# Order of the state-update and score matmul groups within a tensor-engine attention step

A Trainium2 kernel in raw Bass, reviewed for correctness before it was run.

## The reference

~~~python
import numpy as np
import jax
import jax.numpy as jnp
def _softmax(x, axis=-1):
    return jax.nn.softmax(x, axis=axis)
def _gelu(x):
    return jax.nn.gelu(x, approximate=True)
def _silu(x):
    return jax.nn.silu(x)
def _sigmoid(x):
    return jax.nn.sigmoid(x)
def _layernorm(x, axis=-1, eps=1e-05):
    m = jnp.mean(x, axis=axis, keepdims=True)
    v = jnp.var(x, axis=axis, keepdims=True)
    return (x - m) / jnp.sqrt(v + eps)
def _scatter_add(tgt, idx, src, axis=0):
    return tgt.at[idx].add(src)
def _segment_sum(src, seg, n):
    return jax.ops.segment_sum(src, seg, n)
kernel_name = 'mk_prb_d1_jaxref_r8_a6505d'
def setup_inputs(seed: int=0):
    np.random.seed(seed)
    _w = jnp.asarray
    def _L0_attn_setup():
        import jax, jax.numpy as jnp
        import numpy as np
        B, N, D, H, C = (4, 1024, 128, 16, 128)
        HD = D // H
        THRESHOLD = 0.99
        def _chunk_scan(qc, kc, vc, lf):
            mask = jnp.tril(jnp.ones((C, C), bool))
            def step(S, inputs):
                qb, kb, vb, lb = inputs
                o_inter = jnp.einsum('bhid,bhde->bhie', qb * jnp.exp(lb)[..., None], S)
                A = jnp.einsum('bhid,bhjd->bhij', qb, kb)
                diff = jnp.where(mask, lb[..., :, None] - lb[..., None, :], -jnp.inf)
                A = A * jnp.exp(diff)
                o_intra = jnp.einsum('bhij,bhjd->bhid', A, vb)
                tot = lb[..., -1]
                kd = kb * jnp.exp(tot[..., None, None] - lb[..., None])
                S_new = jnp.exp(tot)[..., None, None] * S + jnp.einsum('bhjd,bhje->bhde', kd, vb)
                return (S_new, o_inter + o_intra)
            S0 = jnp.zeros((qc.shape[1], H, HD, HD), qc.dtype)
            _, o = jax.lax.scan(step, S0, (qc, kc, vc, lf))
            return o
        key = jax.random.key(seed)
        ks = jax.random.split(key, 6)
        std = 0.02
        return {'x': jax.random.normal(ks[0], (B, N, D), jnp.float32), 'Wq': jax.random.normal(ks[1], (D, D), jnp.float32) * std, 'Wk': jax.random.normal(ks[2], (D, D), jnp.float32) * std, 'Wv': jax.random.normal(ks[3], (D, D), jnp.float32) * std, 'Wo': jax.random.normal(ks[4], (D, D), jnp.float32) * std, 'Wf': jax.random.normal(ks[5], (H, D), jnp.float32) * std, 'delta': jnp.full((H,), float(np.log(THRESHOLD / (1.0 - THRESHOLD))), jnp.float32), 'norm_weight': jnp.ones((D,), jnp.float32)}
    _L0_attn_in = _L0_attn_setup()
    def _L0_ffn_setup():
        import jax, jax.numpy as jnp
        import numpy as np
        NUM_EXPERTS = 8
        TOP_K = 2
        FIXED_IDX = 0
        D_MODEL = 128
        D_FF = 512
        B, S = (4, 256)
        def _route(flat_x, Wr):
            logits = flat_x @ Wr.T
            probs = jax.nn.softmax(logits.astype(jnp.float32), axis=-1).astype(flat_x.dtype)
            fixed_probs = probs[:, FIXED_IDX:FIXED_IDX + 1]
            remaining = probs[:, 1:]
            other_probs, other_local = jax.lax.top_k(remaining, TOP_K - 1)
            other_idx = other_local + 1
            topk_idx = jnp.concatenate([jnp.full((flat_x.shape[0], 1), FIXED_IDX, dtype=jnp.int32), other_idx], axis=1)
            topk_probs = jnp.concatenate([fixed_probs, other_probs], axis=1)
            topk_probs = topk_probs / jnp.clip(topk_probs.sum(axis=-1, keepdims=True), 1e-09)
            gates = jnp.sum(jax.nn.one_hot(topk_idx, NUM_EXPERTS, dtype=topk_probs.dtype) * topk_probs[..., None], axis=1)
            return gates
        key = jax.random.key(seed)
        ks = jax.random.split(key, 5)
        scale_r = 1.0 / np.sqrt(D_MODEL)
        return {'x': jax.random.normal(ks[0], (B, S, D_MODEL), dtype=jnp.float32), 'Wr': jax.random.normal(ks[1], (NUM_EXPERTS, D_MODEL), dtype=jnp.float32) * scale_r, 'W1': jax.random.normal(ks[2], (NUM_EXPERTS, D_FF, D_MODEL), dtype=jnp.float32) * scale_r, 'W2': jax.random.normal(ks[3], (NUM_EXPERTS, D_MODEL, D_FF), dtype=jnp.float32) * (1.0 / np.sqrt(D_FF)), 'W3': jax.random.normal(ks[4], (NUM_EXPERTS, D_FF, D_MODEL), dtype=jnp.float32) * scale_r}
    _L0_ffn_in = _L0_ffn_setup()
    _d = {'L0_attn_x': _L0_attn_in['x'], 'L0_attn_Wq': _L0_attn_in['Wq'], 'L0_attn_Wk': _L0_attn_in['Wk'], 'L0_attn_Wv': _L0_attn_in['Wv'], 'L0_attn_Wo': _L0_attn_in['Wo'], 'L0_attn_Wf': _L0_attn_in['Wf'], 'L0_attn_delta': _L0_attn_in['delta'], 'L0_attn_norm_weight': _L0_attn_in['norm_weight'], 'L0_ffn_Wr': _L0_ffn_in['Wr'], 'L0_ffn_W1': _L0_ffn_in['W1'], 'L0_ffn_W2': _L0_ffn_in['W2'], 'L0_ffn_W3': _L0_ffn_in['W3']}
    _x0 = _d['L0_attn_x']
    _d['L0_attn_x'] = jax.random.normal(jax.random.fold_in(jax.random.key(seed), 1), (2, 2048, 128), dtype=_x0.dtype)
    del _x0
    return _d
def reference(L0_attn_x, L0_attn_Wq, L0_attn_Wk, L0_attn_Wv, L0_attn_Wo, L0_attn_Wf, L0_attn_delta, L0_attn_norm_weight, L0_ffn_Wr, L0_ffn_W1, L0_ffn_W2, L0_ffn_W3):
    def _L0_attn_ref(x, Wq, Wk, Wv, Wo, Wf, delta, norm_weight):
        import jax, jax.numpy as jnp
        import numpy as np
        B, N, D, H, C = (4, 1024, 128, 16, 128)
        HD = D // H
        THRESHOLD = 0.99
        def _chunk_scan(qc, kc, vc, lf):
            mask = jnp.tril(jnp.ones((C, C), bool))
            def step(S, inputs):
                qb, kb, vb, lb = inputs
                o_inter = jnp.einsum('bhid,bhde->bhie', qb * jnp.exp(lb)[..., None], S)
                A = jnp.einsum('bhid,bhjd->bhij', qb, kb)
                diff = jnp.where(mask, lb[..., :, None] - lb[..., None, :], -jnp.inf)
                A = A * jnp.exp(diff)
                o_intra = jnp.einsum('bhij,bhjd->bhid', A, vb)
                tot = lb[..., -1]
                kd = kb * jnp.exp(tot[..., None, None] - lb[..., None])
                S_new = jnp.exp(tot)[..., None, None] * S + jnp.einsum('bhjd,bhje->bhde', kd, vb)
                return (S_new, o_inter + o_intra)
            S0 = jnp.zeros((qc.shape[1], H, HD, HD), qc.dtype)
            _, o = jax.lax.scan(step, S0, (qc, kc, vc, lf))
            return o
        b, n, d = x.shape
        q = jax.nn.silu(x @ Wq.T)
        k = jax.nn.silu(x @ Wk.T)
        v = x @ Wv.T
        log_f = jax.nn.log_sigmoid(x @ Wf.T + delta)
        nc = n // C
        def to_chunks(t):
            return t.reshape(b, nc, C, H, HD).transpose(1, 0, 3, 2, 4)
        qc, kc, vc = map(to_chunks, (q, k, v))
        lf = jnp.cumsum(log_f.reshape(b, nc, C, H).transpose(1, 0, 3, 2), axis=-1)
        o = _chunk_scan(qc, kc, vc, lf)
        o = o.transpose(1, 0, 3, 2, 4).reshape(b, n, d)
        o = o * jax.lax.rsqrt(jnp.mean(o * o, axis=-1, keepdims=True) + 1e-06) * norm_weight
        return o @ Wo.T
    def _L0_ffn_ref(x, Wr, W1, W2, W3):
        import jax, jax.numpy as jnp
        import numpy as np
        NUM_EXPERTS = 8
        TOP_K = 2
        FIXED_IDX = 0
        D_MODEL = 128
        D_FF = 512
        B, S = (4, 256)
        def _route(flat_x, Wr):
            logits = flat_x @ Wr.T
            probs = jax.nn.softmax(logits.astype(jnp.float32), axis=-1).astype(flat_x.dtype)
            fixed_probs = probs[:, FIXED_IDX:FIXED_IDX + 1]
            remaining = probs[:, 1:]
            other_probs, other_local = jax.lax.top_k(remaining, TOP_K - 1)
            other_idx = other_local + 1
            topk_idx = jnp.concatenate([jnp.full((flat_x.shape[0], 1), FIXED_IDX, dtype=jnp.int32), other_idx], axis=1)
            topk_probs = jnp.concatenate([fixed_probs, other_probs], axis=1)
            topk_probs = topk_probs / jnp.clip(topk_probs.sum(axis=-1, keepdims=True), 1e-09)
            gates = jnp.sum(jax.nn.one_hot(topk_idx, NUM_EXPERTS, dtype=topk_probs.dtype) * topk_probs[..., None], axis=1)
            return gates
        batch, seq, d_model = x.shape
        flat_x = x.reshape(batch * seq, d_model)
        gates = _route(flat_x, Wr)
        out = jnp.zeros_like(flat_x)
        for e in range(NUM_EXPERTS):
            h = jax.nn.silu(flat_x @ W1[e].T) * (flat_x @ W3[e].T)
            out = out + gates[:, e:e + 1] * (h @ W2[e].T)
        return out.reshape(batch, seq, d_model)
    x = L0_attn_x
    xn = _layernorm(x, axis=-1)
    x = x + _L0_attn_ref(xn, L0_attn_Wq, L0_attn_Wk, L0_attn_Wv, L0_attn_Wo, L0_attn_Wf, L0_attn_delta, L0_attn_norm_weight) + _L0_ffn_ref(xn, L0_ffn_Wr, L0_ffn_W1, L0_ffn_W2, L0_ffn_W3)
    return x
_drawn_inputs = setup_inputs
def setup_inputs(seed=0):
    import zlib
    import numpy as np
    out = dict(_drawn_inputs(seed))
    spreads = {'L0_attn_delta': (4.595119953155518, 0.2), 'L0_attn_norm_weight': (1.0, 0.2)}
    factors = {'L0_attn_Wf': 8.0}
    for name, (base, spread) in spreads.items():
        noise = np.random.default_rng([zlib.crc32(name.encode()), seed]).standard_normal(out[name].shape)
        drawn = base * np.exp(spread * noise) if base else spread * noise
        out[name] = jnp.asarray(drawn.astype(out[name].dtype))
    for name, factor in factors.items():
        out[name] = (out[name] * factor).astype(out[name].dtype)
    return out
~~~

## The kernel before

This version passed the check below.

Parts that the change does not touch are left out, as marked.

~~~python
from contextlib import ExitStack
import numpy as np
import concourse.bass as bass
from concourse import mybir
F32 = mybir.dt.float32
F16 = mybir.dt.float16
BF16 = mybir.dt.bfloat16
I32 = mybir.dt.int32
ALU = mybir.AluOpType
ACT = mybir.ActivationFunctionType
AX_X = mybir.AxisListType.X
P = 128
BATCH, SEQ, D = 2, 2048, 128
TOK = BATCH * SEQ
NCH = TOK // P
CPB = NCH // BATCH
H, HD = 16, 8
SUB = 64
NS = P // SUB
E, FF = 8, 512
FB = FF // P
R = E - 1
GRP = 4
NGRP = NCH // GRP
BW = 2 * P
BT = BW // P
N0 = TOK // BW
NBLK = N0 + R - 1
NTILE = NBLK * BT
ROW = D + 2
LN_EPS, RMS_EPS = 1e-5, 1e-6
WS = 64.0
HQ, QR = 4, P // 4
BIG = -1.0e30
DROWS = 3 * H + 3 * NS + SUB
NLB, NSEL = 3 * H, 3 * NS
CG = P // H
COLS = {}
_at = 0
for _name, _n in [("ident", P), ("hmask", H), ("hsel", HQ),
                  ("rank", P), ("ones", P), ("cum", P), ("suffix", P), ("expand", P), ("cmask", CG),
                  ("scan0", R * NCH), ("one7", R), ("order", R), ("fill", NCH), ("blk", NBLK)]:
    COLS[_name] = (_at, _at + _n)
    _at += _n
NCONST = _at
NKEPT = COLS["hsel"][1]
def head_of(row):
    return HQ * (row // QR) + row % HQ
def constants():
    k = np.arange(P)[:, None]
    m = np.arange(P)[None, :]
    same = (k // SUB) == (m // SUB)
    c = np.zeros((P, NCONST), np.float32)
    def put(name, v):
# ... lines 55 to 68 left out
    put("hmask", head_of(k) == np.arange(H)[None])
    put("hsel", k % HQ == np.arange(HQ)[None])
    return c
def decay_constants():
    j = np.arange(P)
    left = np.zeros((NSEL + SUB, P), np.float32)
    for p in range(3):
        for s in range(NS):
            left[s * 3 + p] = (j // SUB == s)
    left[NSEL:] = (np.arange(SUB)[:, None] == (j % SUB)[None])
    right = np.zeros((DROWS, H, SUB), np.float32)
    for p in range(3):
        for h in range(H):
            right[p * H + h, h] = -1
    right[NLB + NSEL:] = np.where(np.arange(SUB)[None, None, :] < np.arange(SUB)[:, None, None], BIG, 0)
    def bits(a):
        return (np.ascontiguousarray(a).view(np.uint32) >> 16).astype(np.uint16)
    return bits(left), bits(right.reshape(DROWS, H * SUB))
def build(nc, x, wqkv, wo, wrf, delta, nw, w13, w2, const, dleft, dright, out,
          k_scr, lb_scr, xsort):
    dleft, dright = dleft.bitcast(BF16), dright.bitcast(BF16)
    with ExitStack() as ctx:
        def sb(name, shape, dt=F32):
            return ctx.enter_context(nc.sbuf_tensor(name, shape, dt))
        def sem(name):
            return ctx.enter_context(nc.semaphore(name))
# ... lines 95 to 126 left out
        PS = ctx.enter_context(nc.psum_tensor("PS", [P, 8, 512], F32))
# ... lines 128 to 136 left out
        sdec = sb("sdec", [P, NCH, H])
        dec = sb("dec", [P, NCH * NS])
        small = sb("small", [P, 12, NCH])
        gate_sb = sb("gate_sb", [P, NTILE])
# ... lines 141 to 155 left out
        Z = Region("Z", 48)
# ... lines 157 to 183 left out
        C = Region("C", 42)
        xnT = C.take([P, 2, GRP * P])
        zero = C.take([P, NTILE, ROW])
        C.again()
        pbuf = C.take([P, 2, H * SUB])
        C.again()
        kT = C.take([P, 4, GRP * P])
        qblk = C.take([P, 2, HQ, P])
        k_now = C.take([P, 2, P])
        vblk = C.take([P, 2, HQ, HQ * (QR + HD)])
        kd = C.take([P, 2, D])
        q_dec = C.take([P, 2, P])
        ebuf = C.take([P, 2, H * SUB // 2])
        assert C.at <= 1024 + NTILE * ROW
        C.again(1024 + NTILE * ROW)
        lbS = C.take([P, 3, NCH // CG * P], BF16)
        lbT = C.take([P, NCH // CG * P])
        lb_sb = C.take([P, NCH * H])
        tot = C.take([P, NCH * NS])
        sel = C.take([P, CG, P])
        late = C.at
        C.again(1024 + NTILE * ROW)
        state = C.take([P, 2, NS, D])
        um = C.take([P, 2, NS, D])
        squares = C.take([P, 2, D])
        oT = C.take([P, 2, D])
# ... lines 210 to 216 left out
        ysb = ffn[:, 3072:3072 + 2 * BT * D].rearrange("p (u t d) -> p u t d", u=2, t=BT)
        def v_of(rows_, b):
            return vblk[rows_, b].rearrange("p q (h y) -> p q h y", y=QR + HD)[:, :, :, 0:HD]
        dL = sb("dL", [DROWS, NCH, P], BF16)
        dR = sb("dR", [DROWS, 2, H * SUB], BF16)
        class Sems(dict):
            def __missing__(self, name):
                self[name] = sem(name)
                return self[name]
        S = Sems()
        NCONSTDMA = 4
        NLBDMA = 3
# ... lines 229 to 233 left out
        EARLY = 16
        block = ctx.enter_context(nc.Block())
        @block.sync
        def _(sp):
# ... lines 238 to 253 left out
            for b in range(2):
                sp.dma_start(dR[0:NLB, b, :], dright[0:NLB, :]).then_inc(S["dstat_in"], 16)
                sp.dma_start(dR[NLB + NSEL:DROWS, b, :], dright[NLB + NSEL:DROWS, :]).then_inc(S["dstat_in"], 16)
            sp.dma_start(dL[NLB:DROWS, :, :], dleft.unsqueeze(1).broadcast_to([NSEL + SUB, NCH, P])
                         ).then_inc(S["dstat_in"], 16)
            load_w(1)
# ... lines 260 to 267 left out
            def load_exponents(cs, b):
                for s in range(NS):
                    sp.dma_start(dR[NLB + 3 * s:NLB + 3 * s + 3, b, :].rearrange("p (h i) -> p h i", i=SUB),
                                 lb_scr[:, bass.ds(cs, 1), :, s * SUB:(s + 1) * SUB].rearrange("p o h i -> p (o h) i")
                                 ).then_inc(S[f"dr_in{b}"], 16)
            def store_exponents():
# ... lines 274 to 326 left out
        def _(pool):
# ... lines 328 to 369 left out
            for n in range(NCH):
                b, c = n % 2, chunk(n // 2, n % 2)
                wait(pool, S["pe_a"], n - 1)
                pool.tensor_tensor(qblk[:, b], qT[:, c * P:(c + 1) * P].unsqueeze(1).broadcast_to([P, HQ, P]),
                                   cc("hsel").unsqueeze(2).broadcast_to([P, HQ, P]), ALU.mult).then_inc(S["pool_qb"], 1)
                wait(pool, S["pe_u"], n - 1)
                pool.tensor_tensor(kd[:, b, :].rearrange("p (q d h) -> p q d h", q=HQ, h=HQ),
                                   k2[:, c, :].rearrange("p (q d h) -> p q d h", q=HQ, h=HQ),
                                   sdec[:, c, :].rearrange("p (q h) -> p q h", h=HQ).unsqueeze(2)
                                   .broadcast_to([P, HQ, HD, HQ]), ALU.mult).then_inc(S["pool_kd"], 1)
                wait(pool, S["pe_av"], n - 1)
                pool.tensor_copy(v_of(slice(0, P), b), v_sb[:, c, :].rearrange("p (q h e) -> p q h e", q=HQ, h=HQ)
                                 ).then_inc(S["pool_v"], 1)
                wait(pool, S["pe_i"], n - 1)
                pool.tensor_tensor(q_dec[:, b, :], qT[:, c * P:(c + 1) * P], elbT[:, c, :], ALU.mult
# ... lines 385 to 407 left out
        def _(act):
# ... lines 409 to 412 left out
            def deviation(g):
                gs = slice(g * GRP, (g + 1) * GRP)
                act.wait_ge(S["ln_aggr"], g + 1)
                act.activation(sdv[:, gs], mean_var[:, g % 2, :, 1], ACT.Sqrt, bias=eps_ln).then_inc(S["ln_sd"], 1)
# ... lines 417 to 447 left out
            act.wait_ge(S["tot_ps"], 1)
            act.activation(dec[:], PS[:, 1, 0:NCH * NS], ACT.Exp).then_inc(S["decays"], 1)
            of_sum = elbT[:].rearrange("p (g c) t -> p c g t", c=CG)
            for k in range(CG):
# ... lines 452 to 475 left out
            def attend(i):
                for b in range(2):
# ... lines 478 to 485 left out
                    if has(2):
                        act.wait_ge(S["pe_av"], n - 1)
                        wait(act, S["pe_w"], n - 3)
                        act.activation(oT[:, b, :].rearrange("p (s i) -> p s i", s=NS), PS[:, 5:7, 0:SUB], ACT.Copy
                                       ).then_inc(S["act_ot"], 1)
                    if has(0):
                        decays(0)
                    if has(2):
                        act.wait_ge(S["act_ot"], n - 1)
                        wait(act, S["pe_ss"], n - 3)
                        act.activation(squares[:, b, :], oT[:, b, :], ACT.Square).then_inc(S["act_sq"], 1)
# ... lines 497 to 548 left out
        def _(dve):
# ... lines 550 to 558 left out
            def statistics(g):
# ... lines 560 to 562 left out
                for j in range(GRP):
                    last = dve.bn_stats(stats[:, u, j, :], x_sb[:, g * GRP + j, :])
                last.then_inc(S["ln_stats"], 1)
                dve.wait_ge(S["ln_stats"], g + 1)
                wait(dve, S["xn_ready"], g - 1)
                wait(dve, S["ln_sd"], g - 1)
                for j in range(GRP):
                    last = dve.bn_aggr(mean_var[:, u, j, :], stats[:, u, j, :])
                last.then_inc(S["ln_aggr"], 1)
            def low_w(e):
                dve.wait_ge(S["w_hi"], e + 1)
# ... lines 574 to 576 left out
            for g in range(NGRP):
                u = g % 2
                gs = slice(g * GRP, (g + 1) * GRP)
                if g + 1 < NGRP:
                    statistics(g + 1)
# ... lines 582 to 584 left out
                for j in range(GRP):
                    c = g * GRP + j
                    last = dve.tensor_scalar(rows[:, c, 0:D], x_sb[:, c, :], mean_var[:, u, j, 0:1], rstd[:, c:c + 1],
                                             ALU.subtract, ALU.mult)
                last.then_inc(S["xn_ready"], 1)
                if g > 0:
                    low_w(g - 1)
# ... lines 592 to 621 left out
            dve.wait_ge(S["lbT_sb"], 1)
            dve.tensor_tensor(tot.rearrange("p (g c s) -> p g c s", c=CG, s=NS),
                              lbT.rearrange("p (g s i) -> p g s i", s=NS, i=SUB)[:, :, :, SUB - 1].unsqueeze(2)
                              .broadcast_to([P, NCH // CG, CG, NS]),
                              cc("cmask").unsqueeze(1).unsqueeze(3).broadcast_to([P, NCH // CG, CG, NS]),
                              ALU.mult).then_inc(S["tot_in"], 1)
            dve.wait_ge(S["rank_ps"], 1)
# ... lines 629 to 638 left out
                                          ALU.mult, ALU.add), "router")
            link(dve.tensor_tensor(eq, rank_ps, off.rearrange("p e c -> p c e"), ALU.add), "router")
            link(dve.tensor_tensor(eq, eq, oh, ALU.mult), "router")
            link(dve.tensor_reduce(slot, eq, AX_X, ALU.add), "router")
            dve.tensor_copy(slot_i[:], slot).then_inc(S["slots"], 1)
            link(dve.tensor_tensor(bcmp, cc("blk")[0:1].unsqueeze(2).broadcast_to([1, NBLK, R - 1]),
                                   nblk[0:1, 1, 0:R - 1].unsqueeze(1).broadcast_to([1, NBLK, R - 1]), ALU.is_ge), "router")
            link(dve.tensor_reduce(bsum, bcmp, AX_X, ALU.add), "router")
            dve.tensor_scalar(expert[:], bsum, 1.0, None, ALU.add).then_inc(S["blocks_known"], 1)
            dve.wait_ge(S["w_lo"], E)
            dve.wait_ge(S["slots"], 1)
            dve.wait_ge(S["blocks_known"], 1)
            dve.wait_ge(S["xl_ready"], NGRP)
            dve.wait_ge(S["init_out"], 16)
            def values(i):
                for v in range(4):
                    g, u = 4 * i + v, v % 2
                    dve.wait_ge(S["kv_ps"], g + 1)
                    dve.tensor_scalar(v_sb[:, bass.ds(g * GRP, GRP), :].rearrange("p c d -> p (c d)"),
                                      PS[:, 4 * u + 3, :], 1.0 / WS, None, ALU.mult).then_inc(S["v_ready"], 1)
            loop(dve, NGRP // 4, values)
            dve.wait_ge(S["lb_moved"], 16 * NLBDMA)
            dve.wait_ge(S["decays"], 2)
            dve.wait_ge(S["elbT"], CG)
            dve.wait_ge(S["gates"], 2)
            link(dve.memset(state[:, :, 0, :], 0.0), "state_zero")
            for v in range(4):
                dve.wait_ge(S[f"k_out{v}"], 16 * (NGRP // 4))
            def attend(i):
                for b in range(2):
                    n, c = 2 * i + b, chunk(i, b)
                    known = isinstance(n, int)
                    def has(k):
                        return not known or 0 <= n - k < NCH
                    def scores(half):
                        dve.wait_ge(S["act_e"], 2 * n + half + 1)
                        dve.wait_ge(S["pe_a"], n + 1)
                        wait(dve, S["pe_av"], n - 1)
                        dve.tensor_tensor(pbuf[:, b, half * 512:(half + 1) * 512].rearrange("p (q x) -> p q x", q=2),
                                          ebuf[:, half, :].rearrange("p (q x) -> p q x", q=2),
                                          PS[:, 1 + 2 * half:3 + 2 * half, 0:HQ * SUB], ALU.mult
                                          ).then_inc(S["dve_p"], 1)
                    if has(0):
                        dve.wait_ge(S["pe_u"], n + 1)
                        wait(dve, S["dve_s0"], n - 1)
                        dve.tensor_tensor(um[:, b].rearrange("p s (h e) -> p s h e", e=HD),
                                          PS[:, 5:7, P:2 * P].rearrange("p s (h e) -> p s h e", e=HD),
                                          cc("hmask").unsqueeze(1).unsqueeze(3).broadcast_to([P, NS, H, HD]),
                                          ALU.mult).then_inc(S["dve_um"], 1)
                        scores(0)
                        scores(1)
                        dve.wait_ge(S["dve_um"], n + 1)
                        wait(dve, S["pe_i"], n - 1)
                        dve.scalar_tensor_tensor(state[:, b, 1, :], state[:, b, 0, :], dec[:, bass.ds(c * NS, 1)],
                                                 um[:, b, 0, :], ALU.mult, ALU.add).then_inc(S["dve_s1"], 1)
                    if has(1):
                        u, cu = 1 - b, chunk(i, b, 1)
                        dve.wait_ge(S["pe_i"], n)
                        dve.wait_ge(S["dve_s1"], n)
                        dve.scalar_tensor_tensor(state[:, u, 0, :], state[:, u, 1, :], dec[:, bass.ds(cu * NS + 1, 1)],
                                                 um[:, u, 1, :], ALU.mult, ALU.add).then_inc(S["dve_s0"], 1)
            loop(dve, CPB, attend, peel=2)
            def sorted_lo(n, u, turn):
                dve.wait_ge(S[f"xrow_in{u}"], 16 * turn + 16)
                dve.tensor_copy(gate_sb[:, bass.ds(n * BT, BT)], xrow[:, u, :, D + 1])
                dve.tensor_copy(ids[:, bass.ds(n * BT, BT)], xrow[:, u, :, D].bitcast(I32)).then_inc(S["id_copied"], 1)
                dve.wait_ge(S["xs_hi"], n + 1)
                if not (isinstance(n, int) and n < 2):
                    dve.wait_ge(S["f_b"], 2 * (N0 + n) - 2)
                dve.tensor_tensor(xsl[:, u, :], PS[:, u, 0:BW], xsh[:, u, :], ALU.subtract).then_inc(S["xs_lo"], 1)
            def hidden(n, u):
                wait(dve, S["f_y"], n - 1)
                for half in range(2):
                    dve.wait_ge(S["f_silu"], 2 * n + half + 1)
                    dve.wait_ge(S["f_b"], 2 * n + half + 1)
                    dve.tensor_tensor(hid[:, u, 2 * half:2 * half + 2, :].rearrange("p f t -> p (f t)"),
                                      silu[:, half, :], PS[:, 3 + 4 * half, :], ALU.mult).then_inc(S["f_h"], 1)
            def add_first(n, u):
                dve.wait_ge(S["f_y"], n + 1)
                for t in range(BT):
                    cx = bass.ds(n * BT + t, 1)
                    dve.wait_ge(S["x_done"], n * BT + t + 1)
                    x_rows = x_sb[:, cx, :].rearrange("p o d -> p (o d)")
                    dve.scalar_tensor_tensor(x_rows, PS[:, 4 + u, t * D:(t + 1) * D], g0[:, cx], x_rows,
                                             ALU.mult, ALU.add).then_inc(S["dve_y"], 1)
            def first_expert(i):
                for v in range(2):
                    n, u = 2 * i + 1 + v, (1 + v) % 2
                    hidden(n, u)
                    add_first(n - 1, 1 - u)
            def routed(i):
                for v in range(2):
                    n, u = 2 * i + 1 + v, (1 + v) % 2
                    sorted_lo(n + 1, 1 - u, i + 1)
                    hidden(N0 + n, u)
            dve.wait_ge(S["pool_qd"], NCH)
            hidden(0, 0)
            loop(dve, N0 // 2 - 1, first_expert)
            sorted_lo(0, 0, 0)
            hidden(N0 - 1, 1)
            add_first(N0 - 2, 0)
            sorted_lo(1, 1, 0)
            hidden(N0, 0)
            add_first(N0 - 1, 1)
            loop(dve, NBLK // 2 - 1, routed)
            hidden(N0 + NBLK - 1, 1)
        @block.tensor
        def _(pe):
            def mm(out_, lhsT, rhs, start=True, stop=True):
                return pe.matmul(out_, lhsT, rhs, start=start, stop=stop)
            def split_product(out_, a_hi, a_lo, b_hi, b_lo):
                mm(out_, a_hi, b_hi, True, False)
                mm(out_, a_hi, b_lo, False, False)
                return mm(out_, a_lo, b_hi, False, True)
            pe.wait_ge(S["const_in"], 16 * NCONSTDMA)
            for g in range(NGRP):
                u = g % 2
                pe.wait_ge(S["xn_ready"], g + 1)
                wait(pe, S["xh_ready"], g - 1)
                for j in range(GRP):
                    last = pe.transpose(PS[:, u, j * P:(j + 1) * P], rows[:, g * GRP + j, 0:D], cc("ident"))
                last.then_inc(S["xnT_ps"], 1)
                pe.wait_ge(S["xnT_sb"], g + 1)
                for j in range(GRP):
                    last = mm(lg[:, g * GRP + j, 0:E + H], xnT[:, u, j * P:(j + 1) * P], wrf_sb[:])
                last.then_inc(S["logits_ready"], 1)
            pe.wait_ge(S["lf_ready"], 1)
            pe.wait_ge(S["xh_ready"], NGRP)
            mm(PS[:, 5, :], cc("cum"), lf)
            mm(PS[:, 6, :], cc("suffix"), lf).then_inc(S["cum_ps"], 1)
            pe.wait_ge(S["onehot"], 1)
            flat = oh.rearrange("p c e -> p (c e)")
            mm(PS[:, 4, 0:NCH * R], cc("rank"), flat)
            mm(PS[:, 4, NCH * R:2 * NCH * R], cc("ones"), flat).then_inc(S["rank_ps"], 1)
            pe.wait_ge(S["lb_sb"], 1)
            for g in range(NCH // CG):
                last = pe.transpose(PS[:, 0, g * P:(g + 1) * P], lb_sb[:, g * P:(g + 1) * P], cc("ident"))
            last.then_inc(S["lbT_ps"], 1)
            pe.wait_ge(S["tot_in"], 1)
            mm(PS[:, 1, 0:NCH * NS], cc("expand"), tot).then_inc(S["tot_ps"], 1)
            pe.wait_ge(S["decays"], 1)
            pe.wait_ge(S["sel"], CG)
            for k in range(CG):
                wait(pe, S["elbT"], k - 1)
                mm(PS[:, 7 - k % 2, :], sel[:, k, :], lbT).then_inc(S["elb_ps"], 1)
            pe.wait_ge(S["decays"], 2)
            pe.wait_ge(S["wq_lo"], 1)
            pe.wait_ge(S["xl_ready"], NGRP)
            def project(i):
                for u in range(2):
                    g = 2 * i + u
                    cols = bass.ds(g * GRP * P, GRP * P)
                    if isinstance(g, int) and g == 1:
                        pe.wait_ge(S["slots"], 1)
                        pe.wait_ge(S["elbT"], CG)
                    wait(pe, S["qk_silu"], 2 * g - 2)
                    for t in range(2):
                        w = slice(t * D, (t + 1) * D)
                        last = split_product(PS[:, 4 * u + t, :], wqh[:, w], wql[:, w], xh[:, cols], xl[:, cols])
                    last.then_inc(S["q_ps"], 1)
                    wait(pe, S["k2_ready"], g - 1)
                    wait(pe, S["v_ready"], g - 1)
                    for j in range(GRP):
                        tok = bass.ds(g * GRP * P + j * P, P)
                        for t in range(1, 3):
                            w = slice(t * D, (t + 1) * D)
                            last = split_product(PS[:, 4 * u + 1 + t, j * D:(j + 1) * D],
                                                 xh[:, tok], xl[:, tok], wqh[:, w], wql[:, w])
                    last.then_inc(S["kv_ps"], 1)
            loop(pe, NGRP // 2, project)
            def up(e, w, bank, hi, lo, blocks):
                for k, f in enumerate(blocks):
                    cols = slice(f * P, (f + 1) * P)
                    wt = [w13h[:, bass.ds(e, 1), w, part, cols].rearrange("p o f -> p (o f)") for part in range(2)]
                    last = split_product(PS[:, bank, k * BW:(k + 1) * BW], wt[0], wt[1], hi, lo)
                return last
            pe.wait_ge(S["w_lo"], E)
            pe.wait_ge(S["qk_silu"], 2 * NGRP)
            pe.wait_ge(S["k2_ready"], NGRP)
            pe.wait_ge(S["v_ready"], NGRP)
            pe.wait_ge(S["dstat_in"], 16 * 5)
            pe.wait_ge(S["dl_in"], 16 * 3)
            pe.wait_ge(S["weights_in"], 16 * 4)
            pe.wait_ge(S["wo_ready"], 1)
            pe.wait_ge(S["state_zero"], 1)
            def step(i, b):
                n = 2 * i + b
                known = isinstance(n, int)
                def has(k):
                    return not known or 0 <= n - k < NCH
                u = 1 - b
                def exponents(half, ahead=0):
                    to, turn = (b + ahead) % 2, i + (b + ahead) // 2
                    pe.wait_ge(S[f"dr_in{to}"], 16 * NS * turn + 16 * NS)
                    wait(pe, S["act_e"], 2 * n + 2 * ahead + half)
                    mm(PS[:, 0, :], dL[:, bass.ds(chunk(i, b, -ahead), 1), :].rearrange("p o t -> p (o t)"),
                       dR[:, to, half * 512:(half + 1) * 512]).then_inc(S["pe_d"], 1)
                if known and n == 0:
                    exponents(0)
                if has(0):
                    pe.wait_ge(S["pool_qb"], n + 1)
                    pe.wait_ge(S[f"k_in{b}"], 16 * i + 16)
                    wait(pe, S["dve_p"], 2 * n)
                    for q in range(HQ):
                        rq = slice(q * QR, (q + 1) * QR)
                        for s in range(NS):
                            tok = slice(s * SUB, (s + 1) * SUB)
                            last = mm(PS[tok, 1 + q, 0:HQ * SUB].rearrange("p (h i) -> p h i", i=SUB),
                                      k_now[rq, b, tok], qblk[rq, b, :, tok])
                    last.then_inc(S["pe_a"], 1)
                    pe.wait_ge(S["pool_kd"], n + 1)
                    pe.wait_ge(S["pool_v"], n + 1)
                    wait(pe, S["act_ot"], n - 1)
                    for s in range(NS):
                        tok = slice(s * SUB, (s + 1) * SUB)
                        last = mm(PS[:, 5 + s, P:2 * P].rearrange("p (q h e) -> p q h e", q=HQ, h=HQ),
                                  kd[tok, b, :], v_of(tok, b))
                    last.then_inc(S["pe_u"], 1)
                    exponents(1)
                if has(2):
                    pe.wait_ge(S["act_ot"], n - 1)
                    wait(pe, S["act_attn"], n - 2)
                    mm(PS[:, 7, 0:D], oT[:, b, :], wo_sb[:]).then_inc(S["pe_w"], 1)
                    pe.wait_ge(S["act_sq"], n - 1)
                    mm(PS[:, 7, D:D + 1], squares[:, b, :], one).then_inc(S["pe_ss"], 1)
                if has(1):
                    wait(pe, S["act_ot"], n - 1)
                    pe.wait_ge(S["dve_um"], min(n + 1, NCH) if known else n + 1)
                    pe.wait_ge(S["dve_s1"], n)
                    wait(pe, S["dve_s0"], n - 2)
                    pe.wait_ge(S["pool_qd"], n)
                    pe.wait_ge(S["dve_p"], 2 * n)
                    for s in range(NS):
                        tok = slice(s * SUB, (s + 1) * SUB)
                        last = mm(PS[:, 5 + s, 0:SUB], state[:, u, s, :], q_dec[:, u, tok], True, False)
                    last.then_inc(S["pe_i"], 1)
                    for k in range(HQ):
                        for q in range(HQ):
                            h = HQ * q + k
                            for s in range(NS):
                                tok = slice(s * SUB, (s + 1) * SUB)
                                last = mm(PS[q * QR:(q + 1) * QR, 5 + s, 0:SUB],
                                          vblk[tok, u, q, k * QR:(k + 1) * QR],
                                          pbuf[tok, u, h * SUB:(h + 1) * SUB], False, k == HQ - 1)
                    last.then_inc(S["pe_av"], 1)
                if has(-1):
                    exponents(0, ahead=1)
            def attend(i):
                for b in range(2):
                    step(i, b)
            def turn_rows(n, u, turn):
                pe.wait_ge(S[f"xrow_in{u}"], 16 * turn + 16)
                wait(pe, S["xs_lo"], n - 1)
                for t in range(BT):
                    last = pe.transpose(PS[:, u, t * P:(t + 1) * P], xrow[:, u, t, 0:D], cc("ident"))
                last.then_inc(S["xs_ps"], 1)
            UNROLL = 10
            block_expert = [pe.alloc_register(f"block_expert{k}") for k in range(UNROLL + 1)]
            def experts_of(n, count):
                pe.load(block_expert[:count], expert[0:1, bass.ds(n, count)])
                return [pe.snap(reg, min_val=1, max_val=E - 1) for reg in block_expert[:count]]
            def up_half(n, e, half, hi, lo):
                wait(pe, S["f_silu"], 2 * n + half - 1)
                wait(pe, S["f_h"], 2 * n + half - 1)
                for w in range(2):
                    up(e, w, 2 + 4 * half + w, hi, lo, (2 * half, 2 * half + 1)).then_inc(S["f_" + "ab"[w]], 1)
            def up_first(n, half):
                tok = bass.ds(n * BW, BW)
                up_half(n, 0, half, xh[:, tok], xl[:, tok])
            def up_routed(n, u, e, half):
                pe.wait_ge(S["xs_hi"], n + 1)
                pe.wait_ge(S["xs_lo"], n + 1)
                up_half(N0 + n, e, half, xsh[:, u, :], xsl[:, u, :])
            def down(n, u, weights):
                pe.wait_ge(S["f_h"], 2 * n + 2)
                for t in range(BT):
                    for f in range(FB):
                        last = mm(PS[:, 4 + u, t * D:(t + 1) * D], hid[:, u, f, t * P:(t + 1) * P], weights[:, f, :],
                                  f == 0, f == FB - 1)
                last.then_inc(S["f_y"], 1)
            def down_first(n, u):
                wait(pe, S["dve_y"], BT * n - BT)
                down(n, u, w2_first[:])
            def down_routed(n, u, e):
                if isinstance(n, int) and n < 2:
                    pe.wait_ge(S["dve_y"], BT * (N0 + n) - BT)
                else:
                    pe.wait_ge(S["y_sb"], BT * n - BT)
                down(N0 + n, u, w2_sb[:, bass.ds(e, 1)].rearrange("p o f d -> p (o f) d"))
            def attend_two(j):
                attend(2 * j)
                attend(2 * j + 1)
            loop(pe, CPB // 2 - 1, attend_two)
            attend_two(CPB // 2 - 1)
            pe.wait_ge(S["act_e"], 2 * NCH)
            pe.wait_ge(S["dve_p"], 2 * NCH)
            step(CPB, 0)
            up_first(0, 0)
            step(CPB, 1)
            pe.wait_ge(S["act_attn"], NCH)
            up_first(0, 1)
            def first_expert(i):
                for v in range(2):
                    n, u = 2 * i + 1 + v, (1 + v) % 2
                    up_first(n, 0)
                    up_first(n, 1)
                    down_first(n - 1, 1 - u)
            loop(pe, N0 // 2 - 1, first_expert)
            turn_rows(0, 0, 0)
            up_first(N0 - 1, 0)
            up_first(N0 - 1, 1)
            down_first(N0 - 2, 0)
            turn_rows(1, 1, 0)
            e = experts_of(0, 1)
            up_routed(0, 0, e[0], 0)
            up_routed(0, 0, e[0], 1)
            down_first(N0 - 1, 1)
            pe.wait_ge(S["w2_in"], 16)
            def routed(i):
                for v in range(UNROLL):
                    n, u = UNROLL * i + 1 + v, (1 + v) % 2
                    turn_rows(n + 1, 1 - u, UNROLL // 2 * i + (v + 2) // 2)
                    if v == 0:
                        e = experts_of(UNROLL * i, UNROLL + 1)
                    up_routed(n, u, e[v + 1], 0)
                    up_routed(n, u, e[v + 1], 1)
                    down_routed(n - 1, 1 - u, e[v])
            assert (NBLK - 2) % UNROLL == 0
            loop(pe, (NBLK - 2) // UNROLL, routed)
            e = experts_of(NBLK - 2, 2)
            up_routed(NBLK - 1, 1, e[1], 0)
            up_routed(NBLK - 1, 1, e[1], 1)
            down_routed(NBLK - 2, 0, e[0])
            down_routed(NBLK - 1, 1, e[1])
def kernel(L0_attn_x, L0_attn_Wq, L0_attn_Wk, L0_attn_Wv, L0_attn_Wo, L0_attn_Wf, L0_attn_delta,
           L0_attn_norm_weight, L0_ffn_Wr, L0_ffn_W1, L0_ffn_W2, L0_ffn_W3):
    import concourse.bacc as bacc
    from concourse.bass_utils import run_bass_kernel_spmd
    dleft, dright = decay_constants()
    arrays = {
        "x": np.ascontiguousarray(L0_attn_x).reshape(TOK, D),
        "wqkv": np.ascontiguousarray(np.stack(
            [np.asarray(w).reshape(HQ, HQ, HD, D).transpose(0, 2, 1, 3).reshape(D, D).T for w in (L0_attn_Wq, L0_attn_Wk)]
            + [np.asarray(L0_attn_Wv).T], 1)),
        "wo": np.ascontiguousarray(np.asarray(L0_attn_Wo).T),
        "wrf": np.ascontiguousarray(np.concatenate([np.asarray(L0_ffn_Wr), np.asarray(L0_attn_Wf)], 0).T),
        "delta": np.ascontiguousarray(L0_attn_delta),
        "nw": np.ascontiguousarray(L0_attn_norm_weight).reshape(D, 1),
        "w13": np.ascontiguousarray(np.stack([np.asarray(L0_ffn_W1), np.asarray(L0_ffn_W3)], 1).transpose(3, 0, 1, 2)),
        "w2": np.ascontiguousarray(np.asarray(L0_ffn_W2).reshape(E, D, FB, P).transpose(3, 0, 2, 1)),
        "const": constants(),
        "dleft": dleft,
        "dright": dright,
    }
    nc = bacc.Bacc("TRN2", target_bir_lowering=False, num_devices=1)
    args = [nc.dram_tensor(n, a.shape, mybir.dt.from_np(a.dtype), kind="ExternalInput").ap() for n, a in arrays.items()]
    args.append(nc.dram_tensor("out", (TOK + NBLK * BW, D), F32, kind="ExternalOutput").ap())
    for n, shape, dt in (("k_scr", (NCH, P, P), F32), ("lb_scr", (3, NCH, H, P), BF16),
                         ("xsort", (NBLK * BW, ROW), F32)):
        args.append(nc.dram_tensor(n, shape, dt, kind="Internal").ap())
    build(nc, *args)
    r = run_bass_kernel_spmd(nc, [arrays], core_ids=[0])
    return np.asarray(r.results[0]["out"])[:TOK].reshape(BATCH, SEQ, D)
~~~

## The change

Each attention step on the tensor engine issues two independent matmul groups for chunk n: the per-half state update `kd` x `vblk` into banks 5 and 6, and the scores `k_now` x `qblk` into banks 1 to 4. The new version issues the state update first. VectorE takes `pe_u` before the scores, so it can start masking `um` earlier, and the tensor engine has work to do while it waits for `k_in` and for the previous chunk's `dve_p`. Each group keeps its own waits and increments.

~~~diff
--- before.py
+++ after.py
@@ -835,8 +835,16 @@
                        dR[:, to, half * 512:(half + 1) * 512]).then_inc(S["pe_d"], 1)
                 if known and n == 0:
                     exponents(0)
                 if has(0):
+                    pe.wait_ge(S["pool_kd"], n + 1)
+                    pe.wait_ge(S["pool_v"], n + 1)
+                    wait(pe, S["act_ot"], n - 1)
+                    for s in range(NS):
+                        tok = slice(s * SUB, (s + 1) * SUB)
+                        last = mm(PS[:, 5 + s, P:2 * P].rearrange("p (q h e) -> p q h e", q=HQ, h=HQ),
+                                  kd[tok, b, :], v_of(tok, b))
+                    last.then_inc(S["pe_u"], 1)
                     pe.wait_ge(S["pool_qb"], n + 1)
                     pe.wait_ge(S[f"k_in{b}"], 16 * i + 16)
                     wait(pe, S["dve_p"], 2 * n)
                     for q in range(HQ):
@@ -845,16 +853,8 @@
                             tok = slice(s * SUB, (s + 1) * SUB)
                             last = mm(PS[tok, 1 + q, 0:HQ * SUB].rearrange("p (h i) -> p h i", i=SUB),
                                       k_now[rq, b, tok], qblk[rq, b, :, tok])
                     last.then_inc(S["pe_a"], 1)
-                    pe.wait_ge(S["pool_kd"], n + 1)
-                    pe.wait_ge(S["pool_v"], n + 1)
-                    wait(pe, S["act_ot"], n - 1)
-                    for s in range(NS):
-                        tok = slice(s * SUB, (s + 1) * SUB)
-                        last = mm(PS[:, 5 + s, P:2 * P].rearrange("p (q h e) -> p q h e", q=HQ, h=HQ),
-                                  kd[tok, b, :], v_of(tok, b))
-                    last.then_inc(S["pe_u"], 1)
                     exponents(1)
                 if has(2):
                     pe.wait_ge(S["act_ot"], n - 1)
                     wait(pe, S["act_attn"], n - 2)
~~~

## The check

The check is the build for the chip, then a run in the instruction-level simulator with its race detector on. The run must end, and the outputs must be finite and agree with the reference within bounds. The ways it can end:

A. it passes
B. a data race: two accesses to the same memory (SBUF, PSUM or DRAM) that nothing orders, a PSUM bank conflict among them
C. a semaphore race: a wait that different increments can meet, or an increment or clear that is not ordered with a wait and can change what the wait sees
D. deadlock or hang: instructions wait on each other for ever, whether the build finds the cycle, the simulator stops, or the run times out
E. NaN or inf turns up in an output or on the way
F. wrong values: finite, but they differ from the reference by more than the check allows
G. a read of memory that was never written or still holds another tile's data, or an access out of bounds
H. the build refuses the kernel: no space, an operand or instruction that the hardware rules do not allow, or a check of the builder such as low-precision accumulation
I. the chip stops the program with an error

## The review, before the run

The arithmetic is unchanged: same operands, banks and flags. The risk lies in waits that used to precede the update group and now follow it. These are `pool_qb`, `k_in{b}` and `wait(pe, S["dve_p"], 2 * n)`.

**Update output, `PS[:, 5:7, P:2 * P]`.** It is written by the PE for every chunk and has one copy only. VectorE reads it into `um`. U(n) may be written only after um(n-1) has been read, so `dve_um >= n` or something that implies it must come first.
- For n >= 2, step n-1 takes its `has(1)` branch. It runs `pe.wait_ge(S["dve_um"], min(n + 1, NCH) ...)` with its own index, which means `dve_um >= n`. That precedes step n, so this case is closed.
- For n = 1, step 0 has neither `has(1)` nor `has(2)`, so it never waits on `dve_um`.
- Previously step 1 ran `dve_p >= 2` before U(1). VectorE issues um(0), `scores(0)`, `scores(1)` in that order, so `dve_p >= 2` implied that um(0) was done.
- Now U(1) comes before that wait. Its own waits are `pool_kd >= 2`, `pool_v >= 2` and `act_ot` at 0, which is empty.

Other paths from um(0) to U(1):
- Pool: `kd` and `vblk` for n = 1 wait on `pe_u` and `pe_av` at 0. Neither passes through VectorE's um(0).
- PE: at the end of step 0, `exponents(0, ahead=1)` waits for `dr_in1` and `act_e >= 2`. The two exponentials of chunk 0 fill the two fresh halves of `ebuf`, so ScalarE has no cause to wait for VectorE's first outputs. Part of that code is not shown, but a reuse wait would be at -1 and 0.
- PE: the step 1 wait `dve_um >= 2` comes after U(1).
- SP: the loads of `dR` for chunk 1 use the second buffer and need nothing from um(0).

No path remains. VectorE's read of banks 5 and 6, columns 128 to 255, for chunk 0 is unordered with the PE's write of the same bytes for chunk 1. The PSUM page of the Trainium skill also makes a PE write beside a VectorE read in one bank and quadrant a collision. In time um(0) probably finishes first, because the PE must pass chunk 0's scores and two exponentials. The values would then be right, but a detector that follows semaphores still sees the pair.

**Banks 5 and 6, columns 0 to 63.** `act_ot >= n-1` still precedes U(n), so ScalarE's read of chunk n-2 is over. The accumulation of chunk n-2 closed in step n-1, and that of chunk n-1 starts after U(n). The bits cleared by U's `start=True` therefore hurt no open group. Safe.

**Banks 1 to 4.** The score group keeps `dve_p >= 2n`, and VectorE's `scores` waits explicitly on `pe_a`. Safe.

**`kd`, `vblk`, `qblk`.** Pool refills on `pe_u`, `pe_av` and `pe_a` at n-1, the chunk two back. None relied on the order of the two groups. Safe.

**First use of banks 5 and 6 after projection.** `qk_silu`, `k2_ready` and `v_ready` are awaited before any step. Safe.

**Counts and deadlock.** `pe_u` and `pe_a` still rise once per chunk. U(n) needs `pool_v` n+1, which needs `pe_av` n-1 from step n-1. It also needs `act_ot` n-1, which needs only earlier steps. There is no cycle.

**Shapes, dtypes and build rules.** The instructions are the same, so nothing new can be refused or go out of range.

The place that deserves the least trust is U(1) in step 1 against um(0). The remaining doubt is an ordering in unshown code, or a detector that reports only overlap in time.

A 13%, B 80%, C 2%, D 2%, E 0.5%, F 1%, G 0.5%, H 0.5%, I 0.5%

Forecast: B

## The result

The version failed with a data race.

~~~text
PsumBankConflict: PSUM bank conflict (core 0): PE WRITE(PS) and the earlier DVE READ(PS) both use PSUM bank 5, partitions 0-31, and nothing orders them: the earlier instruction is DVE instruction #161 and engine PE is only synchronized with DVE instructions through #160. Two engines may not access one 2048-byte PSUM bank within the same 32-partition quadrant at the same time, reads included and whether or not their bytes overlap (here partitions 0-127 on DVE and 0-127 on PE): the bank is one single-ported RAM per partition and the hardware does not arbitrate. On trn2 the NEFF runs to completion and NRT reports TRAINIUM_NC_ERROR_TYPE_PSUM_COLLISION (NRT_EXEC_COMPLETED_WITH_ERR, code 1004), a colliding read can return corrupted data and a colliding Activation or DVE write is mostly dropped; measured for every pairing of a PE write, an Activation read or write and a DVE read or write in one block, clean across quadrants and across banks. Order the two with a semaphore wait, or put them on different banks. (neuron-cc's scheduler fences such pairs, in a pass concourse does not run; Tile serializes the accesses to each PSUM bank.)
Prior Instruction I-1831 : DVE TensorTensor wait:S[pe_u]>=1 out=[dt.float32@C_set+7256:[[10752, 128], [1, 256]]] in=[dt.float32@PS_set+2688:[[4096, 128], [512, 2], [1, 128]], dt.float32@kept_cst_set+128:[[148, 128], [0, 2], [1, 16], [0, 8]]] op=AluOpType.mult  update:S[dve_um]++1
Current Instruction I-2635 :  PE Matmult wait:S[pool_v]>=2 out=[dt.float32@PS_set+2688:[[4096, 128], [1, 128]]] in=[dt.float32@C_set+3968:[[10752, 64], [40, 16], [1, 8]], dt.float32@C_set+4736:[[10752, 64], [1, 128]]] start_tensor_calc=True stop_tensor_calc=True tile_size=(64, 128) tile_position=(0, 0) 
~~~

## The repair

A later version passed the same check. Against the failing version:

~~~diff
--- before.py
+++ after.py
@@ -832,18 +832,19 @@
                     pe.wait_ge(S[f"dr_in{to}"], 16 * NS * turn + 16 * NS)
                     wait(pe, S["act_e"], 2 * n + 2 * ahead + half)
                     mm(PS[:, 0, :], dL[:, bass.ds(chunk(i, b, -ahead), 1), :].rearrange("p o t -> p (o t)"),
                        dR[:, to, half * 512:(half + 1) * 512]).then_inc(S["pe_d"], 1)
                 if known and n == 0:
                     exponents(0)
                 if has(0):
                     pe.wait_ge(S["pool_kd"], n + 1)
                     pe.wait_ge(S["pool_v"], n + 1)
+                    wait(pe, S["dve_um"], n)
                     wait(pe, S["act_ot"], n - 1)
                     for s in range(NS):
                         tok = slice(s * SUB, (s + 1) * SUB)
                         last = mm(PS[:, 5 + s, P:2 * P].rearrange("p (q h e) -> p q h e", q=HQ, h=HQ),
                                   kd[tok, b, :], v_of(tok, b))
                     last.then_inc(S["pe_u"], 1)
                     pe.wait_ge(S["pool_qb"], n + 1)
                     pe.wait_ge(S[f"k_in{b}"], 16 * i + 16)
                     wait(pe, S["dve_p"], 2 * n)
~~~

## Why

The fault is a wait that the moved block used to inherit from its neighbour. The update group writes `PS[:, 5 + s, P:2 * P]`, one region of banks 5 and 6 with no second copy. VectorE reads it as `PS[:, 5:7, P:2 * P]` into `um` and raises `dve_um`. The group for chunk n therefore has to follow the read of chunk n-1. The block never waited for that read by name.

Before the change, step 1 ran the score group first, with `wait(pe, S["dve_p"], 2 * n)`, which is `dve_p` >= 2. VectorE issues the `um` product, then `scores(0)`, then `scores(1)`. The second `dve_p` of chunk 0 therefore stood for the `um` read as well. The change puts the update group ahead of that wait.

In step 1 the waits left in front of it are `pool_kd` >= 2, `pool_v` >= 2 and `act_ot` at 0. None of them carries the `um` read of chunk 0. Step 0 has neither `has(1)` nor `has(2)`, so `pe.wait_ge(S["dve_um"], ...)` has not yet run. In step 1 that wait comes after the update group.

From step 2 on the order holds without `dve_p`. Step n-1 has waited for `dve_um` at `min(n + 1, NCH)` of its own index, which is n.

The message fits this trip exactly:
- The DVE instruction waits on `S[pe_u]>=1` and updates `S[dve_um]`, so it is the `um` product with `n + 1` = 1, chunk 0.
- The PE instruction waits on `S[pool_v]>=2`, so `n + 1` = 2, chunk 1.
- Its output offset 2688 is 5 * 512 + 128: bank 5, column P, the s = 0 matmul of the update group.
- PE is "only synchronized with DVE instructions through #160", and the read is #161.

The events that nothing forbids are these. PE issues the update group of chunk 0, its scores and its exponents. It then passes `pool_kd` and `pool_v` for chunk 1 and writes banks 5 and 6 while VectorE is still reading chunk 0 there, or before it has begun.

The repair is one line, `wait(pe, S["dve_um"], n)`. At n = 1 it requires `dve_um` >= 1, and that increment sits on the reading instruction itself. It covers both banks, because one `um` instruction reads both halves. It is a real ordering of read before write, so it cures the fault and does not merely silence the check. It also keeps the new order: the added line waits for the `um` product of chunk n-1, not for the two score products behind it.

It adds no cycle. The `um` read of chunk 0 needs `pe_u` >= 1, which PE raises in step 0, ahead of the new wait. For n >= 2 the line repeats what step n-1 has already established.

The rest of the moved block was not changed by the repair. Its `pool_kd`, `pool_v` and `act_ot` waits guard other hazards. Since the later version passes with this line alone, the check found nothing further wrong with the reordering.

The evidence does not settle whether the two instructions overlapped in simulated time, or what values the failing version would have produced. The message reports missing order, not wrong numbers.

## On a chip

The hazard is real on the chip: the tool message and the Trainium skill's PSUM page both say that a PE write beside a VectorE read in one bank and quadrant raises a collision (status 1004) and can corrupt the read, and a write that comes first would replace chunk 0's update with chunk 1's. Whether it would strike is a matter of timing that nothing shown measures; in the code PE must first get through chunk 0's scores and its exponent waits, so the read may well finish in time.

## The review in hindsight

The forecast and the cause were both right, down to the instruction pair: the `um` read of chunk 0 against the update write of chunk 1 in step 1.

The deciding step was to ask which earlier wait had implied `dve_um`. The review answered it separately for the steady state and for the start. For n >= 2 it found the explicit `dve_um` wait in the previous step. For n = 1 it saw that "step 0 has neither `has(1)` nor `has(2)`", so the cover had been `dve_p >= 2`, now behind the write. A check of the steady state alone would have closed the question wrongly.

It then went through Pool, ScalarE, PE and SP for another route from the read to the write. Part of that code is left out above; the message's "through #160" confirms that no such route existed. The remark that the values would probably be right stays untested.

## What to carry to other kernels

When a block moves ahead of another block's waits on the same engine, list every hazard those waits covered for it by program order, including those of accesses that the far engine makes earlier in its own order than the increment waited for. Test the first trips of a peeled or guarded loop separately, because a wait inside a guard such as `has(1)` may protect every trip but the first few. If a buffer has a single copy, check whether its writer waits, inside its own block, for the semaphore of each reader; an order borrowed from a neighbour's wait can be lost at the next move.
